# A change to a kernel

A Trainium2 kernel in raw Bass. Each change is traced through the code before it is run; then its result is given, and at the end why.

## The inputs

The reference program's inputs, by name, type and shape:

~~~text
x: float32 [8, 128, 96, 96]
L0_conv_W_in: float32 [256, 128]
L0_conv_b_in: float32 [256]
L0_conv_dw_w: float32 [128, 1, 7]
L0_conv_dw_b: float32 [128]
L0_conv_gamma: float32 [128]
L0_conv_beta: float32 [128]
L0_conv_W_out: float32 [128, 128]
L0_conv_b_out: float32 [128]
L0_ffn_router_w: float32 [128, 8]
L0_ffn_router_b: float32 [8]
L0_ffn_expert_w: float32 [8, 128, 128]
L0_ffn_expert_b: float32 [8, 128]
~~~

## The kernel

This version passes the check below. Parts that the changes do not touch are left out, as marked.

~~~python
import concourse.bass as bass
from concourse import mybir
from contextlib import ExitStack
F32 = mybir.dt.float32
BF16 = mybir.dt.bfloat16
F16 = mybir.dt.float16
ALU = mybir.AluOpType
ACT = mybir.ActivationFunctionType
AX = mybir.AxisListType
B, C, H, W = 8, 128, 96, 96
N = H * W
TAPS = 7
HALO = TAPS // 2
LINE = 96
WIN = LINE + 2 * HALO
KV = WIN + 1
GL = LINE // 2
NG = 4
CH = 4
NCHK = GL // CH
OCT = 8
# ... lines 22 to 28 stand in the diff
EPS_LNC, EPS_MIX, EPS_TOK = 1e-6, 1e-5, 1e-5
H_SCALE = 16.0
W_TOP = 16.0
T_TOP = 1024.0
BV_TOP = 64.0
ONE = 4096.0
ONE_F16 = 0x6C00
Z_SCALE = 64.0
TINY = 1e-18
E = 8
TB = 4 * W
NTB = N // TB
TT = N // 128
TPC = TB // 128
def build(nc, x, w_in, b_in, dw_w, dw_b, gamma, beta, w_out, b_out, router_w, router_b, expert_w, expert_b, out):
    x_v = x.rearrange("b c h w -> b c (h w)")
    out_v = out.rearrange("b c h w -> b c (h w)")
    z_rows = nc.dram_tensor("z_rows", [B, C, N], F32).ap()
    z_cols = nc.dram_tensor("z_cols", [B, C, N], F32).ap()
    top = ExitStack()
    with top:
        def keep(name, shape, dt=F32):
            return top.enter_context(nc.sbuf_tensor(name, shape, dt))
        ident = keep("ident", [128, 128])
        mean_w = keep("mean_w", [128, 128])
        mhalf = keep("mhalf", [128, 1])
        var_sel = keep("var_sel", [128, 31 + RSTD_ROWS])
        row_sel = keep("row_sel", [RSTD_ROWS, 32], BF16)
        wout_hi = keep("wout_hi", [128, 128], F16)
        wout_lo = keep("wout_lo", [128, 128], F16)
        scales = keep("scales", [128, 8])
        proj_b = keep("proj_b", [128, 1])
        psum = [top.enter_context(nc.psum_tensor(f"bank{i}", [128, 512], F32)) for i in range(4)]
        pairs = [top.enter_context(nc.psum_tensor(f"pair{i}", [128, 2, 512], F32)) for i in range(2)]
        mixer(nc, locals())
        experts(nc, locals())
def rstd_rows(nc, dve, i, vr, vparts, var, eps, s_ln, s_inv, s_sqrt, s_root):
    step = [0]
    def link(ins):
        step[0] += 1
        ins.then_inc(s_ln, 1)
        dve.wait_ge(s_ln, i * LN_CHAIN + step[0])
# ... lines 71 to 76 left out
    link(nc.vector.tensor_tensor(vr[:, 3, :], vr[:, 3, :], vr[:, 2, :], ALU.mult))
    link(nc.vector.tensor_copy(vparts, vr[:, 3, :]))
    link(nc.vector.tensor_tensor(vr[:, 0, :], vr[:, 3, :], vparts, ALU.subtract))
    nc.vector.tensor_copy(vparts[32:64, :], vr[32:64, 0, :])
    link(nc.vector.tensor_copy(vparts[64:96, :], vr[64:96, 0, :]))
    link(nc.vector.tensor_tensor(vr[64:96, 1, :], vr[64:96, 0, :], vparts[64:96, :], ALU.subtract))
    nc.vector.tensor_copy(vparts[64:96, :], vr[64:96, 1, :]).then_inc(s_root, 1)
LN_CHAIN = 9
def mixer(nc, g):
    x_v, z_rows, z_cols = g["x_v"], g["z_rows"], g["z_cols"]
    ident, mean_w, mhalf, var_sel, row_sel = g["ident"], g["mean_w"], g["mhalf"], g["var_sel"], g["row_sel"]
    wout_hi, wout_lo, proj_b, scales = g["wout_hi"], g["wout_lo"], g["proj_b"], g["scales"]
    vbank, ubank, pair = g["psum"][0:2], g["psum"][2:4], g["pairs"]
    ctx = ExitStack()
    with ctx:
        def sb(name, shape, dt=F32):
            return ctx.enter_context(nc.sbuf_tensor(name, shape, dt))
        def sem(name):
            return ctx.enter_context(nc.semaphore(name))
        TL, HL = LINE * 2 * C, (H + 2 * HALO) * W
        t_h = sb("t_h", [128, 2 * TL + HL], F16)
        t_lo = t_h[:, 0:TL].rearrange("p (m d c) -> p m d c", m=LINE, d=2)
        t_hi = t_h[:, TL:2 * TL].rearrange("p (m d c) -> p m d c", m=LINE, d=2)
        h_hi = t_h[:, 2 * TL:].rearrange("p (r w) -> p r w", w=W)
        bufs = sb("bufs", [128, 2, C, GL])
        buf_b = bufs[:, 0, :, :]
        y_f = bufs[:, 1, :, :]
        buf_a = y_f.rearrange("p c g -> p (c g)").bitcast(F16).rearrange("p (c g t) -> p c g t", c=C, t=2)
        xc = bufs[:, :, :, :].rearrange("p s c g -> p (s c g)")[:, 0:N]
        OVER = -(-(N - C * GL) // GL)
        h_lo = sb("h_lo", [128, H + 2 * HALO, W], F16)
        sq = sb("sq", [128, 2, LN1])
        hf = sb("hf", [128, 2, LN1])
# ... lines 110 to 116 stand in the diff
        stats = sb("stats", [128, LC, 2, 6])
        st = sb("st", [128, 7, LC, 2])
        rstd = sb("rstd", [128, 2, LC, 2])
        ones3 = sb("ones3", [3, 128], BF16)
        bu3 = sb("bu3", [3, CH, C], BF16)
        negbv = sb("negbv", [1, C])
        edge = sb("edge", [1, 2, 128])
        s_load = sem("weights_loaded")
        s_pc = sem("pool_constants")
        s_dv = sem("dve_step")
        s_ac = sem("act_step")
        s_pe = sem("pe_step")
        s_ready = sem("mixer_weights_ready")
        wctx = ExitStack()
        with wctx:
            def ws(name, shape, dt=F32):
                return wctx.enter_context(nc.sbuf_tensor(name, shape, dt))
            win_n = buf_b[:, 0:6, :].rearrange("p c g -> p (c g)")[:, 0:2 * C].rearrange("p (s d) -> p s d", s=2)
            wout_n = buf_b[:, 6:9, :].rearrange("p c g -> p (c g)")[:, 0:C]
            wf = buf_b[:, 9:15, :].rearrange("p c g -> p (c g)")[:, 0:2 * C].rearrange("p (s d) -> p s d", s=2)
# ... lines 137 to 150 stand in the diff
            mxs = buf_b[:, 61, 0:16]
# ... lines 152 to 157 stand in the diff
                    sp.dma_start(win_n[:, :, :], g["w_in"].rearrange("(s o) d -> o s d", s=2)).then_inc(s_load, 16)
                    sp.dma_start(wout_n, g["w_out"]).then_inc(s_load, 16)
                    sp.dma_start(dwn, g["dw_w"].rearrange("c a k -> c (a k)")).then_inc(s_load, 16)
                    sp.dma_start(cols[:, 0:1], g["b_in"].rearrange("(s c a) -> s c a", s=2, a=1)[1]).then_inc(s_load, 16)
                    for n, v in enumerate(("dw_b", "gamma", "beta", "b_out")):
                        sp.dma_start(cols[:, n + 1:n + 2], g[v].rearrange("(c a) -> c a", a=1)).then_inc(s_load, 16)
                    sp.dma_start(bu_row, g["b_in"].rearrange("(s c) -> s c", s=2)[0:1]).then_inc(s_load, 16)
                    sp.dma_start(bv_row, g["b_in"].rearrange("(s c) -> s c", s=2)[1:2]).then_inc(s_load, 16)
                    sp.wait_ge(s_dv, BU_PARTS)
                    for k in range(3):
                        for j in range(CH):
                            sp.dma_start(bu3[k:k + 1, j, :], bu_part[:, k, :]).then_inc(s_load, 16)
                    sp.wait_ge(s_load, 16 * (10 + 3 * CH))
                @block.gpsimd
                def _(pool):
                    step = [0]
                    def done(ins):
                        step[0] += 1
                        ins.then_inc(s_pc, 1)
                        pool.wait_ge(s_pc, step[0])
                    done(nc.gpsimd.memset(ident[:, :], 0.0))
                    done(nc.gpsimd.affine_select(out=ident[:, :], in_=ident[:, :], compare_op=ALU.not_equal, fill=1.0,
                                                 base=0, pattern=[[-1, 128]], channel_multiplier=1))
                    done(nc.gpsimd.memset(mean_w[:, :], 1.0 / C))
                    done(nc.gpsimd.memset(mhalf[:, :], -0.5))
                    done(nc.gpsimd.memset(var_sel[:, :], 0.0))
                    done(nc.gpsimd.memset(var_sel[:, 31:31 + RSTD_ROWS:32], 1.0 / C))
                    done(nc.gpsimd.memset(row_sel[:, :], 0.0))
                    for k in range(3):
                        done(nc.gpsimd.affine_select(out=row_sel[:, :], in_=row_sel[:, :], compare_op=ALU.not_equal, fill=1.0,
                                                     base=-32 * k, pattern=[[-1, 32]], channel_multiplier=1))
                    done(nc.gpsimd.memset(zband, 0.0))
                    done(nc.gpsimd.affine_select(out=zband, in_=zband, compare_op=ALU.not_equal, fill=1.0,
                                                 base=LINE - 1, pattern=[[-1, LINE - 1 + KV]], channel_multiplier=1))
                    done(nc.gpsimd.memset(last, 0.0))
                    done(nc.gpsimd.memset(last[:, WIN:KV], 1.0))
                    done(nc.gpsimd.memset(ones3[:, :], 1.0))
                    done(nc.gpsimd.memset(ones_f, 1.0))
# ... lines 196 to 206 stand in the diff
                    def done(ins):
                        step[0] += 1
                        ins.then_inc(s_dv, 1)
                        dve.wait_ge(s_dv, step[0])
                    dve.wait_ge(s_load, 16 * 10)
                    done(nc.vector.tensor_scalar(wf[:, :, :], win_n[:, :, :], -1.0, None, ALU.mult))
                    done(nc.vector.tensor_reduce(mxs[:, 0:1], win_n[:, :, :].rearrange("p s d -> p (s d)"), AX.X, ALU.max))
                    done(nc.vector.tensor_reduce(mxs[:, 1:2], wf[:, :, :].rearrange("p s d -> p (s d)"), AX.X, ALU.max))
                    done(nc.vector.tensor_scalar(mxs[:, 2:3], cols[:, 0:1], 1.0 / BV_TOP, None, ALU.mult))
                    done(nc.vector.tensor_scalar(mxs[:, 3:4], cols[:, 0:1], -1.0 / BV_TOP, None, ALU.mult))
                    for j in range(TAPS):
                        done(nc.vector.tensor_copy(dwr[:, j:j + 1], dwn[:, TAPS - 1 - j:TAPS - j]))
                    done(nc.vector.reduce_sum(tmp[:, 0:1], dwn, AX.X))
                    done(nc.vector.tensor_scalar(tmp[:, 1:2], tmp[:, 0:1], cols[:, 0:1], cols[:, 1:2], ALU.mult, ALU.add))
                    done(nc.vector.tensor_reduce(mxs[:, 4:5], dwn, AX.X, ALU.max))
                    done(nc.vector.tensor_scalar(mxs[:, 8:8 + TAPS], dwn, -1.0, None, ALU.mult))
                    done(nc.vector.tensor_reduce(mxs[:, 5:6], mxs[:, 8:8 + TAPS], AX.X, ALU.max))
                    done(nc.vector.tensor_copy(mxs[:, 6:7], tmp[:, 1:2]))
                    done(nc.vector.tensor_scalar(mxs[:, 7:8], tmp[:, 1:2], -1.0, None, ALU.mult))
                    assert step[0] == DVE_NATURAL
                    dve.wait_ge(s_pe, 1)
                    done(nc.vector.tensor_copy(wf[:, :, :], vbank[0][:, 0:2 * C].rearrange("p (s d) -> p s d", s=2)))
                    done(nc.vector.tensor_copy(wof, vbank[1][:, 0:C]))
                    done(nc.vector.tensor_copy(taps, ubank[0][0:TAPS, 0:2 * C]))
                    done(nc.vector.tensor_copy(cb_row[:, 0:C], ubank[1][0:1, 0:C]))
                    done(nc.vector.tensor_copy(cb_row[:, C:2 * C], ubank[1][0:1, 0:C]))
                    done(nc.vector.tensor_reduce(q[:, 0:1], pair[0][0:1, 1, :], AX.X, ALU.max))
                    done(nc.vector.tensor_reduce(q[:, 2:3], pair[1][0:1, 1, 0:2 * C], AX.X, ALU.max))
                    done(nc.vector.tensor_reduce(q[:, 3:4], pair[1][0:1, 1, 2 * C:4 * C], AX.X, ALU.max))
                    done(nc.vector.tensor_scalar(q[:, 0:1], q[:, 0:1], TINY, None, ALU.add))
                    done(nc.vector.reciprocal(q[:, 1:2], q[:, 0:1]))
                    done(nc.vector.tensor_scalar(q[:, 3:4], q[:, 3:4], q[:, 1:2], V_SCALE / ONE, ALU.mult, ALU.mult))
                    done(nc.vector.tensor_reduce(q[:, 4:5], q[:, 2:4], AX.X, ALU.max))
                    done(nc.vector.tensor_scalar(q[:, 4:5], q[:, 4:5], TINY, None, ALU.add))
                    done(nc.vector.reciprocal(q[:, 5:6], q[:, 4:5]))
                    done(nc.vector.tensor_scalar(srow[:, 0:1], q[:, 1:2], W_TOP, None, ALU.mult))
                    done(nc.vector.tensor_scalar(srow[:, 1:2], q[:, 1:2], V_SCALE, None, ALU.mult))
                    done(nc.vector.tensor_scalar(srow[:, 2:3], q[:, 0:1], 1.0 / V_SCALE, None, ALU.mult))
                    done(nc.vector.tensor_scalar(srow[:, 3:4], q[:, 5:6], T_TOP, None, ALU.mult))
                    done(nc.vector.tensor_scalar(srow[:, 4:5], q[:, 5:6], q[:, 1:2], T_TOP * V_SCALE / ONE, ALU.mult, ALU.mult))
                    done(nc.vector.tensor_scalar(srow[:, 5:6], q[:, 4:5], q[:, 0:1], 1.0 / (T_TOP * V_SCALE), ALU.mult, ALU.mult))
                    assert step[0] == DVE_EVAC
                    dve.wait_ge(s_pe, 2)
                    done(nc.vector.tensor_copy(scales[:, 0:6], pair[0][:, 1, 0:6]))
                    done(nc.vector.tensor_tensor(proj_b[:, :], vbank[0][:, 0:1], cols[:, 4:5], ALU.add))
                    done(nc.vector.tensor_scalar(wof, wof, cols[:, 2:3], 0.25, ALU.mult, ALU.mult))
                    assert step[0] == DVE_GAMMA
                    done(nc.vector.tensor_scalar(bu_row, bu_row, scales[0:1, 1:2], None, ALU.mult))
                    done(nc.vector.tensor_copy(bu_part[:, 0, :], bu_row))
                    done(nc.vector.tensor_tensor(bu_res, bu_row, bu_part[:, 0, :], ALU.subtract))
                    done(nc.vector.tensor_copy(bu_part[:, 1, :], bu_res))
                    done(nc.vector.tensor_tensor(bu_row, bu_res, bu_part[:, 1, :], ALU.subtract))
                    done(nc.vector.tensor_copy(bu_part[:, 2, :], bu_row))
                    assert step[0] == BU_PARTS
                    done(nc.vector.tensor_scalar(negbv[:, :], bv_row, scales[0:1, 1:2], -1.0, ALU.mult, ALU.mult))
                    wf2 = wf[:, :, :].rearrange("p s d -> p (s d)")
                    done(nc.vector.tensor_scalar(wf2, wf2, scales[:, 0:1], None, ALU.mult))
                    done(nc.vector.tensor_copy(win_hi[:, :, :], wf[:, :, :]))
# ... lines 265 to 270 stand in the diff
                    done(nc.vector.tensor_reduce(mxs[:, 0:1], wof, AX.X, ALU.max))
                    done(nc.vector.tensor_reduce(mxs[:, 1:2], win_n[:, 0, :], AX.X, ALU.max))
                    assert step[0] == DVE_CENTRED
                    dve.wait_ge(s_pe, 4)
                    done(nc.vector.tensor_reduce(q[:, 6:7], pair[1][0:1, 1, 0:2 * C], AX.X, ALU.max))
                    done(nc.vector.tensor_scalar(q[:, 6:7], q[:, 6:7], TINY, None, ALU.add))
                    done(nc.vector.reciprocal(q[:, 7:8], q[:, 6:7]))
                    done(nc.vector.tensor_scalar(srow[:, 6:7], q[:, 7:8], T_TOP, None, ALU.mult))
                    done(nc.vector.tensor_scalar(srow[:, 7:8], q[:, 6:7], 1.0 / (T_TOP * Z_SCALE), None, ALU.mult))
                    assert step[0] == DVE_OUT
                    dve.wait_ge(s_pe, 5)
                    done(nc.vector.tensor_copy(scales[:, 6:8], pair[0][:, 1, 0:2]))
# ... lines 283 to 301 stand in the diff
                    pe.wait_ge(s_load, 16 * 10)
                    pe.wait_ge(s_pc, POOL_CONSTS)
                    pe.wait_ge(s_dv, DVE_NATURAL)
                    for n, s in enumerate((1, 0)):
                        nc.tensor.matmul(vbank[0][:, n * C:(n + 1) * C], win_n[:, s, :], ident[:, :], start=True, stop=True)
                    nc.tensor.matmul(vbank[1][:, 0:C], wout_n, ident[:, :], start=True, stop=True)
                    nc.tensor.matmul(ubank[0][0:TAPS, 0:C], dwn, ident[:, :], start=True, stop=True)
                    nc.tensor.matmul(ubank[0][0:TAPS, C:2 * C], dwr, ident[:, :], start=True, stop=True)
                    for n in range(8):
                        nc.tensor.matmul(pair[n // 4][0:1, 1, n % 4 * C:(n % 4 + 1) * C], mxs[:, n:n + 1], ident[:, :],
                                         start=True, stop=True)
                    nc.tensor.matmul(ubank[1][0:1, 0:C], tmp[:, 1:2], ident[:, :], start=True, stop=True).then_inc(s_pe, 1)
                    pe.wait_ge(s_dv, DVE_EVAC)
                    nc.tensor.matmul(pair[0][:, 1, 0:6], ones_f, srow[:, 0:6], start=True, stop=True)
                    nc.tensor.matmul(vbank[0][:, 0:1], wof, cols[:, 3:4], start=True, stop=True).then_inc(s_pe, 1)
                    pe.wait_ge(s_dv, DVE_GAMMA)
                    nc.tensor.matmul(vbank[1][:, 0:C], mean_w[:, :], wof, start=True, stop=True).then_inc(s_pe, 1)
                    pe.wait_ge(s_dv, DVE_CENTRED)
                    nc.tensor.matmul(pair[1][0:1, 1, 0:C], mxs[:, 0:1], ident[:, :], start=True, stop=True)
                    nc.tensor.matmul(pair[1][0:1, 1, C:2 * C], mxs[:, 1:2], ident[:, :], start=True, stop=True
# ... lines 322 to 336 stand in the diff
        s_xc = sem("x_centred")
        s_sq = sem("x_squared")
        s_var = sem("var_done")
        s_root = sem("image_rstd_done")
        s_inv = sem("inverse_variance_done")
        s_sqrt = sem("root_done")
        s_ln = sem("rstd_chain")
        s_bc = sem("rstd_broadcast")
        s_one = sem("bias_row_restored")
        s_hf = sem("h_done")
        s_hh = sem("h_high_done")
        s_hl = sem("h_low_done")
        s_halo = sem("halo_rows_done")
        s_v = sem("v_product_done")
        s_u = sem("u_product_done")
        s_vh = sem("v_high_done")
        s_vl = sem("v_low_done")
        s_su = sem("silu_u_done")
        s_conv = sem("conv_done")
        s_sv = sem("silu_conv_done")
        s_yf = sem("y_forward_done")
        s_yr = sem("y_reversed_done")
        s_ch = sem("dve_chain")
        s_mv = sem("variances_ready")
        s_r = sem("line_rstd_ready")
        s_sc = sem("y_forward_scaled")
        s_sb = sem("y_reversed_scaled")
        s_z = sem("z_lines_done")
        s_tr = sem("z_transposed")
        s_zt = sem("z_copied")
        s_zst = [sem(f"z_stored_{i}") for i in range(2)]
        from_one = (s_xc, s_vl, s_su, s_zt, s_var, s_yr, s_zst[0], s_zst[1], s_hl)
        UV = NG * NCHK
        CV = NG * NOCT
        with nc.Block() as block:
# ... lines 372 to 388 left out
            def _(pe):
                with pe.Fori(0, B) as i:
                    def mean(n):
# ... lines 392 to 396 left out
                        nc.tensor.matmul(vbank[n % 2][:, 0:LN1], mean_w[:, :], xc[:, n * LN1:(n + 1) * LN1], start=True, stop=True
                                         ).then_inc(s_mean, 1)
                    def var(n):
# ... lines 400 to 402 left out
                        nc.tensor.matmul(ubank[0][0:RSTD_ROWS, 0:LN1], var_sel[:, 31 - n:31 - n + RSTD_ROWS], sq[:, n % 2, :],
                                         start=(n == 0), stop=(n == NLN1 - 1)).then_inc(s_var, 1)
                    def spread(n):
# ... lines 406 to 409 left out
                        nc.tensor.matmul(vbank[n % 2][:, 0:LN1], row_sel[:, n:n + 1].to_broadcast([RSTD_ROWS, 128]), vparts,
# ... lines 411 to 418 left out
                    def window(h, line, cols, lo, cnt):
                        if cols:
                            return h[:, lo:lo + cnt, line]
                        flat = h[:, :, :].rearrange("p r w -> p (r w)")
                        at = (line + HALO) * W - HALO + lo
                        return flat[:, at:at + cnt]
                    def uv(k):
# ... lines 426 to 436 left out
                        for j in range(CH):
                            o = ub[0:LINE, j * C:(j + 1) * C]
                            for n, (hh, ww) in enumerate(((h_hi, win_hi), (h_hi, win_lo), (h_lo, win_hi))):
                                mm = nc.tensor.matmul(o, window(hh, l0 + j, cols, HALO, LINE), ww[:, 1, :],
                                                      start=False, stop=(n == 2), skip_group_check=True)
                        mm.then_inc(s_u, 1)
                        for j in range(CH):
# ... lines 444 to 451 left out
                            for n, (hh, ww) in enumerate(((h_hi, win_hi), (h_hi, win_lo), (h_lo, win_hi))):
                                mm = nc.tensor.matmul(o, window(hh, l0 + j, cols, 0, WIN), ww[:, 0, :],
                                                      start=first[0], stop=(n == 2), skip_group_check=True)
                                first[0] = False
                        mm.then_inc(s_v, 1)
                    def conv(q):
# ... lines 458 to 463 left out
                        for d in range(2):
                            for c in range(OCT):
                                o = pair[q % 2][:, d, c * GL:(c + 1) * GL]
                                ops = ((TL, 0), (0, 0), (TL, 1))
                                for n, (at, part) in enumerate(ops):
                                    at += d * C + o8 + c
                                    mm = nc.tensor.matmul(o, t_h[0:KV, at:at + 127 * 2 * C + 1:2 * C],
                                                          buf_a[0:KV, o8 + c, :, part],
                                                          start=(c == 0 and n == 0), stop=(n == 2), skip_group_check=True)
                        mm.then_inc(s_conv, 1)
                    def turn(k):
# ... lines 475 to 480 left out
                        for j in range(CH):
                            mm = nc.tensor.transpose(pair[k % 2][:, 0, j * LINE:(j + 1) * LINE],
                                                     y_f[0:LINE, :, ch * CH + j], ident[0:LINE, 0:LINE])
                        mm.then_inc(s_tr, 1)
# ... lines 485 to 497 left out
            def _(act):
                with act.Fori(0, B) as i:
                    def square(n):
                        act.wait_ge(s_xc, START + i * NLN1 + n + 1)
                        act.wait_ge(s_var, START + i * NLN1 + max(n - 1, 0))
                        nc.scalar.activation(sq[:, n % 2, :], xc[:, n * LN1:(n + 1) * LN1], ACT.Square).then_inc(s_sq, 1)
                    def high(n):
                        act.wait_ge(s_hf, i * NLN1 + n + 1)
                        r0 = HALO + n * (LN1 // W)
                        nc.scalar.activation(h_hi[:, r0:r0 + LN1 // W, :].rearrange("p r w -> p (r w)"), hf[:, n % 2, :],
                                             ACT.Copy).then_inc(s_hh, 1)
# ... lines 509 to 514 left out
                    def uv_out(k):
                        grp, ch = divmod(k, NCHK)
                        ls = slice(ch * CH, (ch + 1) * CH)
                        act.wait_ge(s_u, i * UV + k + 1)
                        nc.scalar.activation(buf_b[0:LINE, :, ls].rearrange("p c g -> p g c"),
# ... lines 520 to 524 left out
                        nc.scalar.activation(buf_a[0:WIN, :, ls, 0].rearrange("p c g -> p g c"),
                                             vbank[k % 2][0:WIN, :].rearrange("p (g c) -> p g c", g=CH), ACT.Copy
# ... lines 527 to 529 left out
                    for grp in range(NG):
                        for q in range(grp * NOCT, (grp + 1) * NOCT):
                            act.wait_ge(s_conv, i * CV + q + 1)
                            act.wait_ge(s_yr, START + i * CV + max(q - 1, 0))
                            nc.scalar.activation(sv[0:LINE, q % 2, :, :], pair[q % 2][0:LINE, :, 0:OCT * GL], ACT.Silu,
                                                 scale=scales[0:LINE, 5:6]).then_inc(s_sv, 1)
                        def scale_reversed(c):
                            act.wait_ge(s_r, i * NG * NLC + grp * NLC + c + 1)
                            for l in range(LC):
                                y = buf_b[0:LINE, :, c * LC + l]
                                last = nc.scalar.activation(y, y, ACT.Copy, scale=rstd[0:LINE, c % 2, l, 1:2])
                            last.then_inc(s_sb, 1)
                        scale_reversed(0)
                        for k in range(grp * NCHK, (grp + 1) * NCHK):
# ... lines 544 to 547 left out
                            nc.scalar.activation(zt[:, k % 2, :], pair[k % 2][:, 0, 0:CH * LINE], ACT.Copy).then_inc(s_zt, 1)
                            if grp < NG - 1:
                                uv_out(k + NCHK)
                        if grp == 0:
                            for h in (h_hi, h_lo):
                                nc.scalar.activation(h[:, 0:HALO, 1:W], h[:, H:H + HALO, 0:W - 1], ACT.Copy).then_inc(s_halo, 1)
                                nc.scalar.activation(h[:, H + HALO:H + 2 * HALO, 0:W - 1], h[:, HALO:2 * HALO, 1:W],
                                                     ACT.Copy).then_inc(s_halo, 1)
            @block.gpsimd
            def _(pool):
                for s in from_one:
                    pool.sem_inc(s, START)
                with pool.Fori(0, B) as i:
                    def low(n):
                        pool.wait_ge(s_hh, i * NLN1 + n + 1)
                        r0 = HALO + n * (LN1 // W)
                        o = (slice(None), slice(r0, r0 + LN1 // W), slice(None))
                        nc.gpsimd.tensor_tensor(h_lo[o].rearrange("p r w -> p (r w)"), hf[:, n % 2, :],
                                                h_hi[o].rearrange("p r w -> p (r w)"), ALU.subtract).then_inc(s_hl, 1)
                    for h in (h_hi, h_lo):
                        nc.gpsimd.memset(h[:, HALO - 1, W - HALO:W], 0.0)
# ... lines 569 to 571 left out
                    for grp in range(NG):
                        for q in range(grp * NOCT, (grp + 1) * NOCT):
                            o8 = (q % NOCT) * OCT
                            pool.wait_ge(s_sv, i * CV + q + 1)
                            nc.gpsimd.tensor_tensor(y_f[0:LINE, o8:o8 + OCT, :].rearrange("p c g -> p (c g)"),
                                                    buf_b[0:LINE, o8:o8 + OCT, :].rearrange("p c g -> p (c g)"),
# ... lines 578 to 588 left out
            def _(dve):
                with dve.Fori(0, B) as i:
# ... lines 591 to 596 left out
                    def centre(n):
                        dve.wait_ge(s_mean, i * NLN1 + n + 1)
                        v = xc[:, n * LN1:(n + 1) * LN1]
                        nc.vector.tensor_tensor(v, v, vbank[n % 2][:, 0:LN1], ALU.subtract).then_inc(s_xc, 1)
                    def normal(n):
                        dve.wait_ge(s_bc, i * NLN1 + n + 1)
                        dve.wait_ge(s_hl, START + i * NLN1 + max(n - 1, 0))
                        nc.vector.tensor_tensor(hf[:, n % 2, :], xc[:, n * LN1:(n + 1) * LN1], vbank[n % 2][:, 0:LN1],
# ... lines 605 to 608 left out
                    rstd_rows(nc, dve, i, vr, vparts, ubank[0][0:RSTD_ROWS, 0:LN1], EPS_LNC, s_ln, s_inv, s_sqrt, s_root)
# ... lines 610 to 614 left out
                    def v_low(k):
                        grp, ch = divmod(k, NCHK)
                        ls = slice(ch * CH, (ch + 1) * CH)
                        dve.wait_ge(s_vh, i * UV + k + 1)
                        nc.vector.tensor_tensor(buf_a[0:WIN, :, ls, 1].rearrange("p c g -> p g c"),
                                                vbank[k % 2][0:WIN, :].rearrange("p (g c) -> p g c", g=CH),
                                                buf_a[0:WIN, :, ls, 0].rearrange("p c g -> p g c"), ALU.subtract
                                                ).then_inc(s_vl, 1)
                    def line_stats(grp, c):
                        for l in range(LC):
                            for d, y in enumerate((y_f, buf_b)):
# ... lines 626 to 628 left out
                        nc.vector.tensor_tensor(st[0:LINE, 0, :, :], s[1], s[4], ALU.subtract)
# ... lines 630 to 633 left out
                                                            op0=ALU.mult, op1=ALU.add))
                        nc.vector.tensor_scalar(st[0:LINE, 5 + c % 2, :, :], st[0:LINE, 3, :, :],
                                                1.0 / (C * Z_SCALE ** 2), EPS_MIX / Z_SCALE ** 2,
                                                ALU.mult, ALU.add).then_inc(s_mv, 1)
                    def lines_out(grp, c):
                        dve.wait_ge(s_sc, i * NG * NLC + grp * NLC + c + 1)
                        dve.wait_ge(s_sb, i * NG * NLC + grp * NLC + c + 1)
                        y = y_f[0:LINE, :, c * LC:(c + 1) * LC]
                        last = nc.vector.tensor_tensor(y, y, buf_b[0:LINE, :, c * LC:(c + 1) * LC], ALU.add)
                        last.then_inc(s_z, 1)
                    for k in range(NCHK):
                        v_low(k)
                    for grp in range(NG):
                        for q in range(grp * NOCT, (grp + 1) * NOCT):
                            o8 = (q % NOCT) * OCT
                            dve.wait_ge(s_yf, i * CV + q + 1)
                            b = buf_b[0:LINE, o8:o8 + OCT, :].rearrange("p c g -> p (c g)")
                            nc.vector.tensor_tensor(b, b, sv[0:LINE, q % 2, 1, :], ALU.mult).then_inc(s_yr, 1)
                        dve.wait_ge(s_yr, START + i * CV + (grp + 1) * NOCT)
                        per = LC // CH
                        for c in range(NLC + 2):
                            if c < NLC:
                                line_stats(grp, c)
                            if 1 <= c <= NLC:
                                lines_out(grp, c - 1)
                            if c >= 2 and grp < NG - 1:
                                for k in range((c - 2) * per, (c - 1) * per):
                                    v_low((grp + 1) * NCHK + k)
                    assert chain[0] == CHAIN
CHAIN_PER_CHUNK = 4
V_SCALE = H_SCALE * W_TOP
DVE_NATURAL = 5 + TAPS + 2 + 5
# ... lines 666 to 674 stand in the diff
    wout_hi, wout_lo, proj_b, scales = g["wout_hi"], g["wout_lo"], g["proj_b"], g["scales"]
    bank, pair = g["psum"], g["pairs"]
    ctx = ExitStack()
    with ctx:
        def sb(name, shape, dt=F32):
            return ctx.enter_context(nc.sbuf_tensor(name, shape, dt))
        def sem(name):
            return ctx.enter_context(nc.semaphore(name))
        x1 = sb("x1", [128, N])
        zr = sb("zr", [128, N])
        zc = sb("zc", [128, W, H])
        tok_hi = sb("tok_hi", [128, N], F16)
        tok_lo = sb("tok_lo", [128, N], F16)
        z_hi = sb("z_hi", [128, 2, TB], F16)
        z_lo = sb("z_lo", [128, 2, TB], F16)
        sq = sb("sq_b", [128, 2, TB])
        hf = sb("hf_b", [128, 2, TB])
        vr = sb("vr_b", [RSTD_ROWS, 4, TB])
        vparts = sb("vparts_b", [RSTD_ROWS, TB], BF16)[:, :]
        rw_hi = sb("rw_hi", [128, E], F16)
        rw_lo = sb("rw_lo", [128, E], F16)
        rw = sb("rw", [128, E])
        rb_row = sb("rb_row", [1, E])
        ones_row = sb("ones_row", [1, 128])
        rb = sb("rb", [128, E])
        order = sb("order", [128, E])
        ew_hi = sb("ew_hi", [128, E, C], F16)
        ew_lo = sb("ew_lo", [128, E, C], F16)
        eb3 = sb("eb3", [3, E * C], BF16)
        pb3 = sb("pb3", [3, C], BF16)
        ones3 = sb("ones3_b", [3, TB], BF16)
        mxs = sb("largest", [128, 4])
# ... lines 707 to 721 left out
        s_dv = sem("expert_dve_step")
        s_pe = sem("expert_pe_step")
# ... lines 724 to 731 left out
        with nc.Block() as block:
            @block.sync
            def _(sp):
# ... lines 735 to 738 left out
                sp.wait_ge(s_dv, BIAS_PARTS)
# ... lines 740 to 751 left out
            def _(pe):
# ... lines 753 to 755 left out
                pe.wait_ge(s_dv, EX_NATURAL)
                nc.tensor.matmul(bank[2][0:1, 0:C], proj_b[:, :], ident[:, :], start=True, stop=True)
                for n in range(4):
                    mm = nc.tensor.matmul(bank[1][0:1, n * C:(n + 1) * C], mxs[:, n:n + 1], ident[:, :], start=True, stop=True)
                mm.then_inc(s_pe, 1)
                pe.wait_ge(s_dv, EX_FACTORS)
                nc.tensor.matmul(bank[3][:, 0:6], ones_row[:, :], srow[:, :], start=True, stop=True).then_inc(s_pe, 1)
            @block.vector
            def _(dve):
                step = [0]
                def done(ins):
                    step[0] += 1
                    ins.then_inc(s_dv, 1)
                    dve.wait_ge(s_dv, step[0])
# ... lines 770 to 776 left out
                assert step[0] == EX_NATURAL
                dve.wait_ge(s_pe, 1)
# ... lines 779 to 787 left out
                assert step[0] == EX_FACTORS
                dve.wait_ge(s_pe, 2)
# ... lines 790 to 792 left out
                for row, rest, parts in ((eb_row, eb_res, eb_part), (pb_row, pb_res, pb_part)):
                    done(nc.vector.tensor_copy(parts[:, 0, :], row))
                    done(nc.vector.tensor_tensor(rest, row, parts[:, 0, :], ALU.subtract))
                    done(nc.vector.tensor_copy(parts[:, 1, :], rest))
                    done(nc.vector.tensor_tensor(row, rest, parts[:, 1, :], ALU.subtract))
                    done(nc.vector.tensor_copy(parts[:, 2, :], row))
                assert step[0] == BIAS_PARTS
                done(nc.vector.tensor_scalar(x1[:, 0:E * C], x1[:, 0:E * C], esc[:, 0:1], None, ALU.mult))
                done(nc.vector.tensor_copy(ew_hi[:, :, :], ew))
                done(nc.vector.tensor_tensor(ew_lo[:, :, :], ew, ew_hi[:, :, :], ALU.subtract))
                done(nc.vector.tensor_scalar(rw[:, :], rw[:, :], esc[:, 3:4], None, ALU.mult))
                done(nc.vector.tensor_copy(rw_hi[:, :], rw[:, :]))
                done(nc.vector.tensor_tensor(rw_lo[:, :], rw[:, :], rw_hi[:, :], ALU.subtract))
# ... lines 806 to 842 left out
        TPB = TT // 2
        from_one = (s_x1, s_res, s_xc, s_pj, s_var, s_hf, s_tl, s_fin, s_tr, s_st[0], s_st[1])
        with nc.Block() as block:
# ... lines 846 to 874 left out
            def tb(n):
                return slice(n * TB, (n + 1) * TB)
            @block.tensor
            def _(pe):
                with pe.Fori(0, B) as i:
                    def project(n):
# ... lines 881 to 885 left out
                        for k, (a, b) in enumerate(((wout_hi, z_hi), (wout_hi, z_lo), (wout_lo, z_hi))):
                            mm = nc.tensor.matmul(bank[n % 2][:, 0:TB], a[:, :], b[:, n % 2, :], start=False, stop=(k == 2))
                        mm.then_inc(s_pj, 1)
# ... lines 889 to 892 left out
                    def var(n):
                        pe.wait_ge(s_sq, i * NTB + n + 1)
                        nc.tensor.matmul(bank[3][0:RSTD_ROWS, 0:TB], var_sel[:, 31 - n:31 - n + RSTD_ROWS], sq[:, n % 2, :],
                                         start=(n == 0), stop=(n == NTB - 1)).then_inc(s_var, 1)
                    def spread(n):
# ... lines 898 to 901 left out
                        nc.tensor.matmul(bank[n % 2][:, 0:TB], row_sel[:, n:n + 1].to_broadcast([RSTD_ROWS, 128]), vparts,
# ... lines 903 to 913 left out
                    for t in range(TT):
                        ts = slice(t * 128, (t + 1) * 128)
                        o = pair[0][:, t // TPB, (t % TPB) * E:(t % TPB + 1) * E]
                        for k, (a, b) in enumerate(((tok_hi, rw_hi), (tok_hi, rw_lo), (tok_lo, rw_hi))):
                            mm = nc.tensor.matmul(o, a[:, ts], b[:, :], start=(t % TPB == 0 and k == 0), stop=(k == 2),
                                                  skip_group_check=True)
                    mm.then_inc(s_rt, 1)
                    def expert(t):
                        ts = slice(t * 128, (t + 1) * 128)
                        for half, (free, done) in enumerate(((s_acc, s_ea), (s_part, s_eb))):
                            if t >= 2:
                                pe.wait_ge(free, i * TT + t - 1)
                            o = pair[half][:, t % 2, :]
                            es = slice(half * 4, half * 4 + 4)
                            nc.tensor.matmul(o, ones3[:, 0:128], eb3[:, half * 4 * C:(half + 1) * 4 * C], start=True, stop=False)
                            for k, (a, b) in enumerate(((tok_hi, ew_hi), (tok_hi, ew_lo), (tok_lo, ew_hi))):
                                mm = nc.tensor.matmul(o, a[:, ts], b[:, es, :].rearrange("p e c -> p (e c)"),
                                                      start=False, stop=(k == 2))
                            mm.then_inc(done, 1)
                    def turn(t):
# ... lines 934 to 938 left out
                        mm = nc.tensor.transpose(bank[n % 2][:, (t % TPC) * 128:(t % TPC + 1) * 128], fin[:, t % 2, :],
                                                 ident[:, :])
                        mm.then_inc(s_tr, 1)
# ... lines 942 to 948 left out
            def _(act):
                with act.Fori(0, B) as i:
                    def z_high(n):
                        act.wait_ge(s_za, i * NTB + n + 1)
                        act.wait_ge(s_pj, START + i * NTB + max(n - 1, 0))
                        nc.scalar.activation(z_hi[:, n % 2, :], zr[:, tb(n)], ACT.Copy).then_inc(s_zh, 1)
# ... lines 955 to 958 left out
                    def high(n):
                        act.wait_ge(s_hf, START + i * NTB + n + 1)
                        nc.scalar.activation(tok_hi[:, tb(n)], hf[:, n % 2, :], ACT.Copy).then_inc(s_th, 1)
# ... lines 962 to 973 left out
                    for t in range(TT):
                        act.wait_ge(s_eb, i * TT + t + 1)
                        act.wait_ge(s_fin, START + i * TT + max(t - 1, 0))
                        for e in range(4):
                            last = nc.scalar.activation(part[:, t % 2, e, :], pair[1][:, t % 2, e * C:(e + 1) * C], ACT.Copy,
                                                        scale=gate[:, t, 4 + e:5 + e])
                        last.then_inc(s_part, 1)
            @block.gpsimd
            def _(pool):
                for s in from_one:
                    pool.sem_inc(s, START)
                with pool.Fori(0, B) as i:
                    def z_low(n):
                        pool.wait_ge(s_zh, i * NTB + n + 1)
                        nc.gpsimd.tensor_tensor(z_lo[:, n % 2, :], zr[:, tb(n)], z_hi[:, n % 2, :], ALU.subtract
                                                ).then_inc(s_zl, 1)
                    def low(n):
                        pool.wait_ge(s_th, i * NTB + n + 1)
                        nc.gpsimd.tensor_tensor(tok_lo[:, tb(n)], hf[:, n % 2, :], tok_hi[:, tb(n)], ALU.subtract
# ... lines 993 to 1008 left out
            def _(dve):
                with dve.Fori(0, B) as i:
# ... lines 1011 to 1015 left out
                    def z_sum(n):
# ... lines 1017 to 1019 left out
                        rows = TB // W
                        v = zr[:, tb(n)].rearrange("p (h w) -> p h w", w=W)
# ... lines 1022 to 1028 left out
                    def centre(n):
                        dve.wait_ge(s_mean, i * NTB + n + 1)
                        nc.vector.tensor_tensor(zr[:, tb(n)], x1[:, tb(n)], bank[2][:, 0:TB], ALU.subtract
# ... lines 1032 to 1044 left out
                    rstd_rows(nc, dve, i, vr, vparts, bank[3][0:RSTD_ROWS, 0:TB], EPS_TOK, s_ln, s_inv, s_sqrt, s_root)
# ... lines 1046 to 1052 left out
                    for half in range(2):
                        ts = slice(half * TPB, (half + 1) * TPB)
                        last = nc.vector.tensor_scalar(lg[:, ts, :].rearrange("p t e -> p (t e)"),
                                                       pair[0][:, half, 0:TPB * E], esc[:, 5:6], None, ALU.mult)
                    link(last)
# ... lines 1058 to 1069 left out
                    nc.vector.tensor_tensor(lg[:, :, :], lg[:, :, :], spread(m1), ALU.subtract).then_inc(s_ge, 1)
# ... lines 1071 to 1080 left out
                    assert chain[0] == GATE_CHAIN
                    def gated(t):
# ... lines 1083 to 1085 left out
                        nc.vector.tensor_scalar(a, pair[0][:, t % 2, 0:C], gate[:, t, 0:1], None, ALU.mult).then_inc(s_gs, 1)
                        for e in range(1, 4):
                            dve.wait_ge(s_gs, i * (3 * TT) + 3 * t + e)
                            last = nc.vector.scalar_tensor_tensor(out=a, in0=pair[0][:, t % 2, e * C:(e + 1) * C],
                                                                  scalar=gate[:, t, e:e + 1], in1=a,
                                                                  op0=ALU.mult, op1=ALU.add)
                            last.then_inc(s_gs if e < 3 else s_acc, 1)
# ... lines 1093 to 1103 left out
                    assert (TT - 1) // TPC * TPC <= TT + LAG - 1 - LAG
# ... lines 1105 to 1110 left out
def kernel(**inputs):
# ... lines 1112 to 1121 left out
    args.append(nc.dram_tensor("out_0", (B, C, H, W), F32, kind="ExternalOutput").ap())
# ... lines 1123 to 1125 left out
~~~

## The check

Each version is built for the chip and then run in the instruction-level simulator with its race detector on. The run must end, and the outputs must be finite and agree with the reference within bounds. A version can fail by a data race, a semaphore race, a deadlock, NaN or inf, wrong values, a read of memory that it has not written, or a refusal by the build. The simulator fills memory that was never written with NaN and refuses most reads of bytes that still belong to an earlier tile. The race detector takes semaphore waits and drains, with what follows from them, as order. Queue order serves between TensorE's matmuls and transposes, except in the row-tile case below; on another engine it does not order a compute instruction's write after an earlier compute instruction's read, whatever the distance. It also counts as data races, when nothing orders them, two engines on one PSUM bank and 32-partition quadrant, reads included; two matmuls from different row tiles of one tiling mode into one bank and quadrant; and two Pool instructions in which different Q7 cores both read or both write the same 16 partitions, the cores being counted from each operand's start partition. A wait on an engine's compute instruction covers its earlier compute instructions. Most reads of SBUF or PSUM bytes last written under another tensor's name are refused, padding included.

## Change 1, to the kernel above

~~~diff
--- before.py
+++ after.py
@@ -22,7 +22,7 @@
 NOCT = C // OCT
 LC = 4
 NLC = GL // LC
-LN1 = 3 * W
+LN1 = 4 * W
 NLN1 = N // LN1
 RSTD_ROWS = 3 * 32
 START = 1
@@ -110,7 +110,7 @@
         sv = sb("sv", [128, 2, 2, OCT * GL])
         sv_flat = sv[0:RSTD_ROWS, :, :, :].rearrange("p a b n -> p (a b n)")
         vr = sv_flat[:, 0:4 * LN1].rearrange("p (k n) -> p k n", k=4)
-        vparts = sv_flat[:, 4 * LN1:4 * LN1 + LN1 // 2].bitcast(BF16)
+        vparts = sb("vparts", [RSTD_ROWS, LN1], BF16)[:, :]
         zt = sb("zt", [128, 2, CH * LINE])
         win_hi = sb("win_hi", [128, 2, C], F16)
         win_lo = sb("win_lo", [128, 2, C], F16)
@@ -137,14 +137,16 @@
             wof = buf_b[:, 15:18, :].rearrange("p c g -> p (c g)")[:, 0:C]
             dwn = buf_b[:, 18, 0:TAPS]
             dwr = buf_b[:, 19, 0:TAPS]
+            tap_hl = buf_b[0:TAPS, 67:73, :].rearrange("p c g -> p (c g)").bitcast(F16)[:, 0:4 * C]
+            cb_hl = buf_b[0:1, 73:79, :].rearrange("p c g -> p (c g)").bitcast(F16)[:, 0:4 * C]
             cols = buf_b[:, 20, 0:6]
             tmp = buf_b[:, 21, 0:2]
             taps = buf_b[0:TAPS, 22:28, :].rearrange("p c g -> p (c g)")[:, 0:2 * C]
             cb_row = buf_b[0:1, 28:34, :].rearrange("p c g -> p (c g)")[:, 0:2 * C]
             bu_row = buf_b[0:1, 34:37, :].rearrange("p c g -> p (c g)")[:, 0:C]
             bu_res = buf_b[0:1, 37:40, :].rearrange("p c g -> p (c g)")[:, 0:C]
-            zband = buf_b[0:TAPS, 40:46, :].rearrange("p c g -> p (c g)")[:, 0:LINE - 1 + KV]
-            last = buf_b[0:1, 46:49, :].rearrange("p c g -> p (c g)")[:, 0:KV]
+            zband = buf_b[0:TAPS, 40:46, :].rearrange("p c g -> p (c g)").bitcast(F16)[:, 0:LINE - 1 + KV]
+            last = buf_b[0:1, 46:49, :].rearrange("p c g -> p (c g)").bitcast(F16)[:, 0:KV]
             bu_part = buf_b[0:1, 49:58, :].rearrange("p c g -> p (c g)").bitcast(BF16)[:, 0:3 * C]\
                 .rearrange("p (k c) -> p k c", k=3)
             bv_row = buf_b[0:1, 58:61, :].rearrange("p c g -> p (c g)")[:, 0:C]
@@ -152,6 +154,11 @@
             q = buf_b[0:1, 62, 0:8]
             srow = buf_b[0:1, 63, 0:8]
             ones_f = buf_b[0:1, 64:67, :].rearrange("p c g -> p (c g)")[:, 0:128]
+            SLOTS = 4
+            def slot(m):
+                return pair[m % 2][0:KV, m // 2 % 2, :]
+            def both_parts(m):
+                return t_h[0:KV, 0:2 * TL].rearrange("p (k m n) -> p k m n", k=2, m=LINE)[:, :, m, :]
             with nc.Block() as block:
                 @block.sync
                 def _(sp):
@@ -196,11 +203,11 @@
                     done(nc.gpsimd.memset(edge[:, :, :], 0.0))
                     done(nc.gpsimd.memset(edge[:, 0, 0:HALO], 1.0))
                     done(nc.gpsimd.memset(edge[:, 1, WIN - HALO:WIN], 1.0))
+                    assert step[0] == POOL_CONSTS
                     done(nc.gpsimd.memset(h_hi[:, :, :], 0.0))
                     done(nc.gpsimd.memset(h_lo[:, :, :], 0.0))
                     done(nc.gpsimd.memset(buf_a[:, :, :, 0], ONE))
                     done(nc.gpsimd.memset(buf_a[:, :, :, 1], 0.0))
-                    assert step[0] == POOL_CONSTS
                 @block.vector
                 def _(dve):
                     step = [0]
@@ -265,6 +272,12 @@
                     done(nc.vector.tensor_tensor(win_lo[:, :, :], wf[:, :, :], win_hi[:, :, :], ALU.subtract))
                     done(nc.vector.tensor_scalar(taps, taps, scales[0:TAPS, 3:4], None, ALU.mult))
                     done(nc.vector.tensor_scalar(cb_row, cb_row, scales[0:1, 4:5], None, ALU.mult))
+                    for d in range(2):
+                        lo, hi = slice(d * C, (d + 1) * C), slice((2 + d) * C, (3 + d) * C)
+                        done(nc.vector.tensor_copy(tap_hl[:, hi], taps[:, lo]))
+                        done(nc.vector.tensor_tensor(tap_hl[:, lo], taps[:, lo], tap_hl[:, hi], ALU.subtract))
+                        done(nc.vector.tensor_copy(cb_hl[:, hi], cb_row[:, lo]))
+                        done(nc.vector.tensor_tensor(cb_hl[:, lo], cb_row[:, lo], cb_hl[:, hi], ALU.subtract))
                     dve.wait_ge(s_pe, 3)
                     done(nc.vector.tensor_tensor(wof, wof, vbank[1][:, 0:C], ALU.subtract))
                     done(nc.vector.tensor_scalar(win_n[:, 0, :], wof, -1.0, None, ALU.mult))
@@ -283,19 +296,17 @@
                     done(nc.vector.tensor_scalar(wof, wof, scales[:, 6:7], None, ALU.mult))
                     done(nc.vector.tensor_copy(wout_hi[:, :], wof))
                     done(nc.vector.tensor_tensor(wout_lo[:, :], wof, wout_hi[:, :], ALU.subtract))
-                    for n in range(LINE // 2):
-                        dve.wait_ge(s_ac, n + 1)
-                        nc.vector.tensor_tensor(
-                            t_lo[0:KV, 2 * n:2 * n + 2, :, :].rearrange("p m d c -> p (m d c)"), pair[n % 2][0:KV, 0, :],
-                            t_hi[0:KV, 2 * n:2 * n + 2, :, :].rearrange("p m d c -> p (m d c)"),
-                            ALU.subtract).then_inc(s_ready, 1)
+                    assert step[0] == DVE_SETUP
+                    for m in range(1, LINE, 2):
+                        dve.wait_ge(s_pe, 6 + m)
+                        nc.vector.tensor_copy(both_parts(m), slot(m).rearrange("p (k n) -> p k n", k=2)).then_inc(s_ready, 1)
                     dve.wait_ge(s_ready, LINE // 2)
                 @block.scalar
                 def _(act):
-                    for n in range(LINE // 2):
-                        act.wait_ge(s_pe, 6 + n)
-                        nc.scalar.activation(t_hi[0:KV, 2 * n:2 * n + 2, :, :].rearrange("p m d c -> p (m d c)"),
-                                             pair[n % 2][0:KV, 0, :], ACT.Copy).then_inc(s_ac, 1)
+                    for m in range(0, LINE, 2):
+                        act.wait_ge(s_pe, 6 + m)
+                        nc.scalar.activation(both_parts(m), slot(m).rearrange("p (k n) -> p k n", k=2), ACT.Copy
+                                             ).then_inc(s_ac, 1)
                     act.wait_ge(s_ac, LINE // 2)
                 @block.tensor
                 def _(pe):
@@ -322,15 +333,12 @@
                                      ).then_inc(s_pe, 1)
                     pe.wait_ge(s_dv, DVE_OUT)
                     nc.tensor.matmul(pair[0][:, 1, 0:2], ones_f, srow[:, 6:8], start=True, stop=True).then_inc(s_pe, 1)
-                    for n in range(LINE // 2):
-                        if n >= 2:
-                            pe.wait_ge(s_ready, n - 1)
-                        for j in range(2):
-                            m = 2 * n + j
-                            o = pair[n % 2][0:KV, 0, j * 2 * C:(j + 1) * 2 * C]
-                            nc.tensor.matmul(o, zband[:, LINE - 1 - m:LINE - 1 - m + KV], taps, start=True, stop=False)
-                            mm = nc.tensor.matmul(o, last, cb_row, start=False, stop=True)
-                        mm.then_inc(s_pe, 1)
+                    pe.wait_ge(s_dv, DVE_SETUP)
+                    for m in range(LINE):
+                        if m >= SLOTS:
+                            pe.wait_ge(s_ready if m % 2 else s_ac, (m - SLOTS) // 2 + 1)
+                        nc.tensor.matmul(slot(m), zband[:, LINE - 1 - m:LINE - 1 - m + KV], tap_hl, start=True, stop=False)
+                        nc.tensor.matmul(slot(m), last, cb_hl, start=False, stop=True).then_inc(s_pe, 1)
         XL = 8
         s_x = [sem(f"x_part_loaded_{n}") for n in range(XL)]
         s_mean = sem("mean_done")
@@ -666,9 +674,10 @@
 DVE_EVAC = DVE_NATURAL + 20
 DVE_GAMMA = DVE_EVAC + 3
 BU_PARTS = DVE_GAMMA + 6
-DVE_CENTRED = BU_PARTS + 6 + 4
+DVE_CENTRED = BU_PARTS + 6 + 8 + 4
 DVE_OUT = DVE_CENTRED + 5
-POOL_CONSTS = 23
+DVE_SETUP = DVE_OUT + 4
+POOL_CONSTS = 19
 def experts(nc, g):
     x_v, z_rows, z_cols, out_v = g["x_v"], g["z_rows"], g["z_cols"], g["out_v"]
     ident, mean_w, mhalf, var_sel, row_sel = g["ident"], g["mean_w"], g["mhalf"], g["var_sel"], g["row_sel"]
~~~

### Trace

1. Hunks, in order.
 - `LN1 = 4 * W`: 288 becomes 384, so `NLN1` goes from 32 to 24. This touches `sq`, `hf`, `vr`, `vparts`, the vbank and ubank spans, and every count made with `NLN1`.
 - `vparts` becomes its own tensor [96, 384] BF16 instead of the tail of `sv`.
 - `tap_hl` and `cb_hl` are new F16 views in `buf_b` rows 67:79; `zband` and `last` become F16 views.
 - `SLOTS`, `slot(m)` and `both_parts(m)` are new.
 - The pool assert moves above the four large memsets.
 - DVE gains eight splitting instructions.
 - The evacuation of the Toeplitz matrices is split: even m on ACT, odd m on DVE.
 - PE waits `DVE_SETUP` and does two F16 matmuls of 512 columns per m, over four banks.
 - Constants: `DVE_CENTRED` +8, `DVE_SETUP` new, `POOL_CONSTS` 19.

2. LN1 shapes. 9216 / 384 = 24 exactly. A matmul output of 384 fp32 is 1536 bytes, within one 2 KiB bank. `var_sel[:, 31 - n:...]` at n = 23 covers 8:104 of 127 columns; its ones at 31, 63 and 95 land on rows n, n+32, n+64, and n ≤ 23 stays below 32. `row_sel[:, n:n + 1]` has 32 columns. `h_hi` rows are r0 = 3 + 4n, the last being 95:99, which is HALO + H. `xc` ends at 9216. The load lines are left out; a part of N/8 = 1152 holds three whole blocks of 384, so the size itself brings no straddle. The wait's formula is not printed.

3. Does `vr` still fit? `sv_flat` has 2·2·8·48 = 1536 elements; 4·384 = 1536, an exact fit. The old `vparts` slice would have overrun, which is why it moved. The new tail 1296:1536 lies in `sv[:, 1, 1]`, which DVE itself reads in the `s_yr` product. Can the next image's `vr` write pass that read? `dve.wait_ge(s_yr, START + i * CV + (grp + 1) * NOCT)` waits for those reads. Pool's reads of the other half were awaited through `s_yf`.

4. New `vparts`: `link(nc.vector.tensor_copy(vparts, vr[:, 3, :]))` writes all 96 rows before the 32:64 and 64:96 rewrites, and `s_root` follows. PE's spread therefore reads written bytes under one name. In the next image DVE overwrites them; had spread finished? `normal(n)` waits `s_bc` to i·24+n+1 for each n, so all spreads of image i completed first. The experts' tensor is named `vparts_b`, so the names do not clash.

5. Space, in bytes per partition. `t_h` (2·24576+9792)·2 = 117888; `bufs` 49152; `h_lo` 19584; `sq` and `hf` 3072 each; `sv` 6144; `vparts` 768; `zt` 3072; `win_hi` and `win_lo` 1024 together; `stats`, `st`, `rstd` 480; `ones3` 256; `bu3` 1024; `negbv` 512; `edge` 1024. Sum 207072. The kept tensors are 512+512+4+508+64+256+256+32+4 = 2148. Total 209220. The Trainium skill's SBUF page gives about 208 KiB usable; about 3,600 remain, more than modest alignment of about 25 tensors takes.

6. Setup views. Rows 67:73 hold 6·48 = 288 fp32 = 576 F16, and 512 are used; 73:79 likewise. The earlier views end with `ones_f` at 64:67, so nothing overlaps. `zband` needs 95+103 = 198 of 576 F16 and `last` 103 of 288 fp32-sized halves. All F16 offsets are multiples of 2 bytes, even at odd LINE-1-m.

7. Pool count: ident 2, mean_w 3, mhalf 4, var_sel 6, row_sel 10, zband 12, last 14, ones3 15, ones_f 16, edge 19. The assert holds. Does the setup read `h_hi`, `h_lo` or `buf_a` before their memsets? Its views lie in `buf_b` (bufs slot 0) and `t_h[:, 0:2*TL]`; `buf_a` is slot 1 and `h_hi` is the tail of `t_h`. Pool waits each memset itself through `done`, inside the block, so the main block starts after them.

8. DVE count after `BU_PARTS`: negbv, wf2, win_hi, win_lo, taps, cb_row = 6; two trips of four = 8; wof, win_n and two reduces = 4. That matches 6+8+4. After `DVE_OUT`: the scales copy, the wof scaling, wout_hi, wout_lo = 4, so `DVE_SETUP` agrees. Each new split instruction goes through `done`, so `tap_hl[:, hi]` has landed before it is subtracted. For d = 0 and 1 the lo spans are 0:128 and 128:256 and the hi spans 256:384 and 384:512; all 512 columns are written.

9. Arithmetic. `zband` has its one at column 95 + partition, so slice m puts tap k on row m + k, at most 101. `last` puts its one on row 102. No two terms meet, so each output is one F16 value times 1.0, plus zeros. Formerly hi was the rounding of that same tap and lo the F16 remainder; the split before the matmul gives the same values. `both_parts(m)` addresses k·TL + m·256 + n: k = 0 is `t_lo`, fed by columns 0:256 (lo), and k = 1 is `t_hi`, fed by hi. The order agrees.

10. Matmul legality: K = 7 and K = 1, M = 103, N = 512, both operands F16 starting at partition 0, output one whole bank. Per slot, `start=True` then `start=False`; no other group opens in that bank between them.

11. PE loop. m = 0..3 use pair0 bank 0, pair1 bank 0, pair0 bank 1, pair1 bank 1. Bank 1 of both pairs carried row maxima and broadcast scales; could DVE still be reading them? `pe.wait_ge(s_dv, DVE_SETUP)` comes after the scales copy and every earlier reduce. m = 4 waits `s_ac` ≥ 1 (ACT finished m = 0); m = 5 waits `s_ready` ≥ 1 (m = 1); m = 50 waits `s_ac` ≥ 24, and the 24th ACT trip is m = 46, the same slot; m = 95 waits `s_ready` ≥ 46, the trip m = 91. Each reuse is covered.

12. Consumers: PE's fifth increment is the scale broadcast, so matmul m brings `s_pe` to 6 + m, the value both engines wait for. The last is 101. ACT reads only pair0 and DVE only pair1, so those two never share a bank, and PE writes a slot only after its reader has finished. There is no cycle: the first four need no evacuation. Both engines end on 48 increments, matching `LINE // 2`. Their `t_h` writes use different m and so disjoint bytes. The removed DVE wait on `s_ac` guarded reads of `t_hi`, which DVE no longer makes.

13. Weighing: every count agrees, the space fits, and no new access lacks an order. The riskiest new access is PE writing bank 1 of the pairs, which earlier row results used; `pe.wait_ge(s_dv, DVE_SETUP)` closes it. The left-out load waits are the remaining uncertainty. The forecast is a pass.

Verdict before the run: it passes the check (chance of passing: 88 in 100).

### Result

The version passed the check.

## Why change 1 passed

A near version failed with a data race:

~~~text
PsumBankConflict: PSUM bank conflict (core 0): Activation READ(pair0) and the earlier DVE READ(pair0) both use PSUM bank 4, partitions 0-31, and nothing orders them: the earlier instruction is DVE instruction #76 and engine Activation is only synchronized with DVE instructions through #75.
Prior Instruction I-293 : DVE TensorCopy wait:S[pe_step]>=6 out=[dt.float16@t_h_set:[[58944, 103], [1, 256]]] in=[dt.float32@pair0_set+256:[[1024, 103], [1, 256]]]  update:S[mixer_weights_ready]++1
[cut]
~~~

From that version to this one (the hunks that bear on the fault; 2 others are left out):

~~~diff
--- before.py
+++ after.py
@@ -296,16 +298,15 @@
                     done(nc.vector.tensor_tensor(wout_lo[:, :], wof, wout_hi[:, :], ALU.subtract))
                     assert step[0] == DVE_SETUP
-                    for m in range(LINE):
+                    for m in range(1, LINE, 2):
                         dve.wait_ge(s_pe, 6 + m)
-                        nc.vector.tensor_copy(t_lo[0:KV, m, :, :].rearrange("p d c -> p (d c)"), slot(m)[:, 2 * C:4 * C]
-                                              ).then_inc(s_ready, 1)
-                    dve.wait_ge(s_ready, LINE)
+                        nc.vector.tensor_copy(both_parts(m), slot(m).rearrange("p (k n) -> p k n", k=2)).then_inc(s_ready, 1)
+                    dve.wait_ge(s_ready, LINE // 2)
                 @block.scalar
                 def _(act):
-                    for m in range(LINE):
+                    for m in range(0, LINE, 2):
                         act.wait_ge(s_pe, 6 + m)
-                        nc.scalar.activation(t_hi[0:KV, m, :, :].rearrange("p d c -> p (d c)"), slot(m)[:, 0:2 * C], ACT.Copy
+                        nc.scalar.activation(both_parts(m), slot(m).rearrange("p (k n) -> p k n", k=2), ACT.Copy
                                              ).then_inc(s_ac, 1)
-                    act.wait_ge(s_ac, LINE)
+                    act.wait_ge(s_ac, LINE // 2)
                 @block.tensor
                 def _(pe):
@@ -336,6 +337,5 @@
                     for m in range(LINE):
                         if m >= SLOTS:
-                            pe.wait_ge(s_ready, m - SLOTS + 1)
-                            pe.wait_ge(s_ac, m - SLOTS + 1)
+                            pe.wait_ge(s_ready if m % 2 else s_ac, (m - SLOTS) // 2 + 1)
                         nc.tensor.matmul(slot(m), zband[:, LINE - 1 - m:LINE - 1 - m + KV], tap_hl, start=True, stop=False)
                         nc.tensor.matmul(slot(m), last, cb_hl, start=False, stop=True).then_inc(s_pe, 1)
~~~

The place most open to breakage is the evacuation of the four PSUM slots, where ACT and DVE drain in parallel. The message gives the rule: two engines on one PSUM bank and quadrant conflict, reads included, unless something orders them. The Trainium skill's PSUM page states the same for the hardware, ScalarE read with VectorE read included.

In the near version both engines ran `for m in range(LINE)`, ACT reading `slot(m)[:, 0:2 * C]` and DVE `slot(m)[:, 2 * C:4 * C]`. These are disjoint columns of one bank, and both reads were released by the same `s_pe` value. The message names that pair: DVE's TensorCopy waiting `pe_step` >= 6, reading `pair0_set+256`, against an Activation read of `pair0` in bank 4.

Here `for m in range(0, LINE, 2)` gives ACT the even m and `for m in range(1, LINE, 2)` gives DVE the odd ones. Since `slot(m)` takes `pair[m % 2]`, ACT reads only pair0 and DVE only pair1. Each slot now has one reader, so `pe.wait_ge(s_ready if m % 2 else s_ac, (m - SLOTS) // 2 + 1)` covers its reuse. Earlier DVE reads of pair0, such as the `scales[:, 6:8]` copy, precede `DVE_SETUP`, which PE awaits before the matmuls that release ACT.

The trace in hindsight. The forecast was right. Step 12 decided it: "ACT reads only pair0 and DVE only pair1, so those two never share a bank"; step 11's reuse counts recompute (m = 50 needs 24, and the 24th ACT trip is m = 46; m = 95 needs 46, trip m = 91). Step 6 is false in "`last` 103 of 288 fp32-sized halves": three rows of 48 fp32 are 144 fp32, which is 288 F16 elements; 103 still fit. Step 13 named PE's writes to bank 1 as the riskiest access, while the near run shows it was the two engines' parallel reads. Step 2 left the load wait's formula open, as unprinted; the pass settles that doubt for the simulator only.

When two engines share the draining of PSUM and nothing orders their reads, check that they split it by bank (or quadrant) and not by columns of one bank, since even two reads conflict unless something orders them; then check that each bank's reuse wait covers the engine that reads it.
